# A change to a kernel

A Trainium2 kernel in raw Bass for eight cores. Each change is traced through the code before it is run; then its result is given, and at the end why.

## The inputs

From the reference program:

~~~python
kernel_name = 'mk_seq_preln_d1_jaxref_1024_004a15'
def setup_inputs(seed: int = 0):
    np.random.seed(seed)
    _w = jnp.asarray
    def _L0_attn_setup():
        import jax, jax.numpy as jnp
        import numpy as np
        key = jax.random.key(seed)
        ks = jax.random.split(key, 6)
        B, S, E, N, D = (2, 2048, 1024, 16, 64)
        x = jax.random.normal(ks[0], (B, S, E), dtype=jnp.float32)
        proj_weight = jax.random.normal(ks[1], (E, N, D), dtype=jnp.float32) / jnp.sqrt(float(E))
        attn_weight = jax.random.normal(ks[2], (N, D, D), dtype=jnp.float32) * 0.02
        value_weight = jax.random.normal(ks[3], (N, D, D), dtype=jnp.float32) * 0.02
        lim = 1.0 / np.sqrt(E)
        out_w = jax.random.uniform(ks[4], (E, E), dtype=jnp.float32, minval=-lim, maxval=lim)
        out_b = jax.random.uniform(ks[5], (E,), dtype=jnp.float32, minval=-lim, maxval=lim)
        return {'x': x, 'proj_weight': proj_weight, 'attn_weight': attn_weight, 'value_weight': value_weight, 'out_w': out_w, 'out_b': out_b}
    _L0_attn_in = _L0_attn_setup()
    def _L0_ffn_setup():
        import jax, jax.numpy as jnp
        import numpy as np
        HIDDEN = 1024
        INNER = 4096
        def _weight_quant(w):
            scale = 1.0 / jnp.clip(jnp.mean(jnp.abs(w)), 1e-05)
            wq = jnp.clip(jnp.round(w * scale), -1.0, 1.0) / scale
            return w + jax.lax.stop_gradient(wq - w)
        def _act_quant(x):
            scale = 127.0 / jnp.clip(jnp.max(jnp.abs(x), axis=-1, keepdims=True), 1e-05)
            xq = jnp.clip(jnp.round(x * scale), -128.0, 127.0) / scale
            return x + jax.lax.stop_gradient(xq - x)
        def _bitlinear(x, w):
            return jnp.einsum('bsi,oi->bso', _act_quant(x), _weight_quant(w))
        key = jax.random.key(seed)
        k0, k1, k2, k3 = jax.random.split(key, 4)
        x = jax.random.normal(k0, (4, 2048, HIDDEN), dtype=jnp.float32)
        w_gate = jax.random.normal(k1, (INNER, HIDDEN), dtype=jnp.float32) / np.sqrt(HIDDEN)
        w_up = jax.random.normal(k2, (INNER, HIDDEN), dtype=jnp.float32) / np.sqrt(HIDDEN)
        w_down = jax.random.normal(k3, (HIDDEN, INNER), dtype=jnp.float32) / np.sqrt(INNER)
        return {'x': x, 'w_gate': w_gate, 'w_up': w_up, 'w_down': w_down}
    _L0_ffn_in = _L0_ffn_setup()
    _d = {
        "L0_attn_x": _L0_attn_in["x"],
        "L0_attn_proj_weight": _L0_attn_in["proj_weight"],
        "L0_attn_attn_weight": _L0_attn_in["attn_weight"],
        "L0_attn_value_weight": _L0_attn_in["value_weight"],
        "L0_attn_out_w": _L0_attn_in["out_w"],
        "L0_attn_out_b": _L0_attn_in["out_b"],
        "L0_ffn_w_gate": _L0_ffn_in["w_gate"],
        "L0_ffn_w_up": _L0_ffn_in["w_up"],
        "L0_ffn_w_down": _L0_ffn_in["w_down"],
    }
    _x0 = _d["L0_attn_x"]
    _d["L0_attn_x"] = jax.random.normal(jax.random.fold_in(jax.random.key(seed), 1), (4, 4096, 1024), dtype=_x0.dtype)
    del _x0
    return _d
~~~

## The kernel

This version passes the check below. Parts that the changes do not touch are left out, as marked.

~~~python
import numpy as np
import concourse.bass as bass
import concourse.mybir as mybir
from concourse.bass_utils import run_bass_kernel_spmd
from contextlib import ExitStack
F32 = mybir.dt.float32
BF16 = mybir.dt.bfloat16
F16 = mybir.dt.float16
F8 = mybir.dt.float8e4
ALU = mybir.AluOpType
AFT = mybir.ActivationFunctionType
AX = mybir.AxisListType
M23 = 1.5 * 2.0**23
LAM = 64.0 / 63.0
QS = 63.0 / 4096
KQ = QS / 16
S, E = 4096, 1024
SEQ = 2048
INNER = 4096
NP = 8
NB = 8
NT = 32
NRC = 32
NBK = 32
NIT = NBK * NRC
NTT = SEQ // 128
NIB = INNER // 512
NCH = 24
BATCH = []
for _n in range(NBK):
    _it = _n * NRC
    for _k in range(12):
        BATCH.append((_it, 2 if _k % 3 == 2 else 3))
        _it += BATCH[-1][1]
NBT = len(BATCH)
FIRST = ([("q", 0, k) for k in range(4)] +
         [("mht", 0), ("vb", 7), ("mt", 0), ("mhb", 0), ("ws",), ("mb", 0)])
JOB_AT = {2: ("mht", 1), 5: ("mhb", 1)}
for _p in range(1, NP):
    _jobs = ([("q", _p, k) for k in range(4)] + [("mt", _p), ("mb", _p)] +
             [("v", _p, k) for k in range(8)])
    for _k, _j in enumerate(_jobs):
        JOB_AT[48 * (_p - 1) + 3 * (2 + _k) + 2] = _j
for _k in range(16):
    JOB_AT[48 * 7 + 3 * _k + 2] = ("w", _k // 2, _k % 2)
JOB_AT[53] = ("wd",)
JOB_NO = {j: i for i, j in enumerate(FIRST + [JOB_AT[t] for t in sorted(JOB_AT)])}
NPC = 18
CHUNKS = list(range(16, 24)) + list(range(16)) + [24, 25] + list(range(16, 24))
SIDE = [(j, i, w) for j, c in enumerate(CHUNKS) for i in range(2)
        for w in (("size",) if j < 8 else ("round", "sign") if c < NCH else ("split",))]
SIDE_AT = {3 * (_u * 123 // len(SIDE)) + 2: _x for _u, _x in enumerate(SIDE)}
LOAD_AT = {t + 1: (j + 1, i) for t, (j, i, w) in SIDE_AT.items()
           if w != "round" and j + 1 < len(CHUNKS)}
STORE_AT = {t + 1: CHUNKS[j] for t, (j, i, w) in SIDE_AT.items() if w == "sign" and i == 1}
PROJ_CHUNK = [24, 25] + list(range(16))
def size_step(u):
    return 2 + 20 * u // 13
def passes(s):
    return [u for u in range(2 * NPC) if size_step(u) == s]
def pieces_at(s):
    return [u for u in range(2 * NPC) if (size_step(u - 4) + 1 if u >= 4 else -1) == s]
def jobs_before(t):
    return len(FIRST) + sum(1 for u in JOB_AT if u < t)
def stores(s):
    return 4 if s % 8 < 2 else 2
def stored_before(s):
    return sum(stores(u) for u in range(min(s, 64)) if u % 4 == s % 4)
def tile_after(s):
    if s < 0 or s % 2:
        return None
    r = 4 * (s // 8 + 1) + (s % 8) // 2
    return r if r < NT else None
def build_program():
    nc = bass.Bass("TRN2", target_bir_lowering=False)
    x_full = nc.dram_tensor("x_full", [S, E], F32, kind="ExternalInput").ap()
    pw_h = nc.dram_tensor("pw", [E, E], F32, kind="ExternalInput").ap()
    awp_h = nc.dram_tensor("awp", [8 * 128, 64], F32, kind="ExternalInput").ap()
    vwt_h = nc.dram_tensor("vwt", [8 * 128, 64], F32, kind="ExternalInput").ap()
    owT_h = nc.dram_tensor("owT", [E, E], F32, kind="ExternalInput").ap()
    ob_h = nc.dram_tensor("ob", [1, E], F32, kind="ExternalInput").ap()
    wgT_h = nc.dram_tensor("wgT", [E, INNER], F32, kind="ExternalInput").ap()
    wuT_h = nc.dram_tensor("wuT", [E, INNER], F32, kind="ExternalInput").ap()
    wdT_h = nc.dram_tensor("wdT", [INNER, E], F32, kind="ExternalInput").ap()
    id32_h = nc.dram_tensor("id32", [128, 128], F32, kind="ExternalInput").ap()
    idbf_h = nc.dram_tensor("idbf", [128, 128], F16, kind="ExternalInput").ap()
    msk_h = nc.dram_tensor("msk", [8, 16], F32, kind="ExternalInput").ap()
    y_h = nc.dram_tensor("y", [SEQ, E], F32, kind="ExternalOutput").ap()
    h_d = nc.dram_tensor("h_d", [NP, 2, 2, 64, S], F16, kind="Internal").ap()
    at_d = nc.dram_tensor("at_d", [NTT, 128, NP, 2, 128], F16, kind="Internal").ap()
    rc_d = nc.dram_tensor("rc_d", [NBK, 2, 512], F32, kind="Internal").ap()
    wgq_h = nc.dram_tensor("wgq", [128, NIB, 8, 512], F8, kind="Internal").ap()
    wuq_h = nc.dram_tensor("wuq", [128, NIB, 8, 512], F8, kind="Internal").ap()
    wdq_h = nc.dram_tensor("wdq", [128, 32, E], F8, kind="Internal").ap()
    def w_chunk(c):
        if c < 8:
            return wgT_h[c * 128:(c + 1) * 128, :]
        if c < 16:
            return wuT_h[(c - 8) * 128:(c - 7) * 128, :]
        if c < 24:
            return wdT_h[(c - 16) * 512:(c - 15) * 512, :].rearrange("(t q) n -> q t n", q=128)
        return owT_h[(c - 24) * 512:(c - 23) * 512, :].rearrange("(t q) n -> q t n", q=128)
    es = ExitStack()
    sem = lambda n: es.enter_context(nc.semaphore(n))
    def alloc(st, n, s, d):
        return st.enter_context(nc.sbuf_tensor(n, s, d))
    def psum(st, n, d=F32, w=512):
        return st.enter_context(nc.psum_tensor(n, [128, w], d))
# ... lines 109 to 111 left out
    ones32 = alloc(es, "ones32", [128, 128], F32)
    onesb = alloc(es, "onesb", [128, 2, 32], BF16)
    msk = alloc(es, "msks", [8, 16], F32)
    eps_t = alloc(es, "eps_t", [128, 1], F32)
# ... lines 116 to 157 left out
    with ExitStack() as p2:
# ... lines 159 to 163 left out
        w32 = alloc(p2, "w32", [128, 3, 2, 1536], F32)
        wlo = alloc(p2, "wlo", [128, 3, 2, 1536], BF16)
        vv.append(alloc(p2, "vv1", [128, 2, NRC, 128], F16))
        qq.append(alloc(p2, "qq1", [128, 2, SEQ], F16))
# ... lines 168 to 170 left out
        ps = psum(p2, "ps", F32, 6 * 512)
        psm = psum(p2, "psm")
        av = psum(p2, "av")
    sums = rbc
# ... lines 175 to 220 left out
    def g_rows(j):
        return f_gT2 if j == NTT - 1 else f_gT
    vv32 = vv[0].rearrange("q h c n -> q (h c n)").bitcast(F32)
    hb32 = hb.bitcast(F32)
# ... lines 225 to 230 left out
    def bank(b):
        return ps[:, b * 512:(b + 1) * 512]
    def score(hx, m):
        o = hx * (3072 - 512 * m)
        return ps[:, o:o + m * 512]
    def raw_pw(u):
        return pw_in[u % 8][:, (u // 8) * 512:(u // 8) * 512 + 512]
    def x_row(i):
        return (xr if i % 4 < 2 else xr2)[:, i % 2, :]
    d_id = sem("d_id"); d_c = sem("d_c"); v_c = sem("v_c"); d_bd = sem("d_bd"); g_bd0 = sem("g_bd0")
    g_bd = sem("g_bd"); g_bq = sem("g_bq")
# ... lines 242 to 250 left out
    d_raw = [sem(f"d_raw{i}") for i in range(4)]; a_wa = sem("a_wa")
    v_as = sem("v_as"); v_mh = sem("v_mh"); t_ms = sem("t_ms"); v_ms = sem("v_ms")
    d_hb = [sem("d_hb0"), sem("d_hb1")]
    t_v0 = sem("t_v0"); v_v0 = sem("v_v0")
    t_s = sem("t_s"); a_e = sem("a_e"); v_wl = sem("v_wl"); t_av = sem("t_av")
    v_sm = sem("v_sm"); t_al = sem("t_al"); v_ae = sem("v_ae"); d_t = sem("d_t"); v_rc = sem("v_rc")
    d_rs = sem("d_rs"); d_rb = sem("d_rb"); v_at = sem("v_at")
    a_au = sem("a_au"); v_ah = sem("v_ah"); d_ah = sem("d_ah")
# ... lines 259 to 272 left out
    q_bank = [bank(2), bank(1), bank(3), bank(0)]
    job_bank = {("mht", 0): bank(0), ("mhb", 0): bank(1), ("mt", 0): bank(2), ("ws",): bank(0),
                ("mb", 0): bank(3), ("vb", 7): ps16[:, 1024:2048]}
    def turned(i, c):
        if c < 0:
            return 5 * i - 3 if i else 1
        return 5 * i + c + 3 if i < NTT - 1 else 5 * i + c + 2
    def job_out(j):
        return q_bank[j[2]] if j[:2] == ("q", 0) else job_bank.get(j, bank(3))
    def q_stage(p, k):
        if p:
            return qst
        return xa.bitcast(F16)[:, k, 0:1024].rearrange("q (l n) -> q l n", l=2)
    blk = es.enter_context(nc.Block())
    @blk.sync
    def _(sy):
        def load_x(r):
            if r >= 4:
                sy.wait_ge(v_ln, r - 3)
            sy.dma_start(out=xa[:, r % 4, :],
                         in_=x_full[r * 128:(r + 1) * 128, :]).then_inc(d_xa[r % 4], 16)
# ... lines 294 to 310 left out
        for s in range(-1, 64):
# ... lines 312 to 318 left out
            for u in pieces_at(s):
                c, i = PROJ_CHUNK[u // 2], u % 2
                if u >= 4:
                    sy.wait_ge(a_wa, u - 3)
                src = w_chunk(c)[:, 2048 * i:2048 * i + 2048] if c < 16 else w_chunk(c)[:, 2 * i:2 * i + 2, :]
                sy.dma_start(out=raw[u // 2 % 2][:, 2048 * i:2048 * i + 2048],
                             in_=src).then_inc(d_raw[u % 4], 16)
        def load_hb(p):
            sy.dma_start(out=hb[:, p % 2],
                         in_=h_d[p].rearrange("h l d s -> (l d) h s")).then_inc(d_hb[p % 2], 16)
        def load_piece(j, i):
            c, cp = CHUNKS[j], CHUNKS[j - 1] if j else None
            if cp is None:
                sy.wait_ge(a_wa, 2 * NPC)
            elif j <= 8:
                sy.wait_ge(a_wd, 2 * (j - 1) + i + 1)
            elif cp < NCH:
                sy.wait_ge(a_tq, 2 * cp + i + 1)
            else:
                sy.wait_ge(v_ow, 4 * (cp - NCH) + 2 * i + 2)
            o = slice(i * 2048, (i + 1) * 2048)
            src = w_chunk(c)[:, o] if c < 16 else w_chunk(c)[:, 2 * i:2 * i + 2, :]
            sy.dma_start(out=raw[0][:, o], in_=src).then_inc(d_rp[i], 16)
        def gather_sums(n):
            sy.wait_ge(v_sm, n + 1)
            for g in range(4):
                sy.dma_start(out=t16[:, 4 * g:4 * g + 4],
                             in_=sums[32 * g:32 * g + 1, :]).then_inc(d_t, 16)
        def spread_recips(n):
            sy.wait_ge(v_rc, n + 1)
            sy.dma_start(out=rc_d[n].rearrange("h (q c) -> q h c", c=4),
                         in_=rcp[:].rearrange("q (h c) -> q h c", h=2)
                         ).then_inc(d_rs, 16)
            sy.wait_ge(d_rs, 16 * (n + 1))
            for hx in range(2):
                sy.dma_start(out=rbc[64 * hx:64 * hx + 64, :],
                             in_=rc_d[n, hx:hx + 1, :].partition_broadcast(64)
                             ).then_inc(d_rb, 16)
        for i in range(2):
            load_piece(0, i)
        for t in range(NBT):
# ... lines 360 to 362 left out
            if n == 30 and bt == 0:
                sy.wait_ge(t_av, 48 * 7)
                sy.wait_ge(d_ah, 16 * 29)
                for i in range(2):
# ... lines 367 to 388 left out
        spread_recips(NBK - 1)
        sy.wait_ge(t_av, NBT)
        for ib in range(2, NIB):
            sy.dma_start(out=f_wu[:, ib], in_=wuq_h[:, ib]).then_inc(d_wu[ib], 16)
# ... lines 393 to 414 left out
    def _(gp):
        gp.memset(vwf[:], 0.0)
        gp.drain().then_inc(g_bd0, 1)
        gp.wait_ge(d_bd, 64)
        gp.tensor_copy(bdv[:, 0], vwf[:])
        gp.drain()
        gp.tensor_tensor(bdv[:, 1], vwf[:], bdv[:, 0], ALU.subtract)
        gp.drain().then_inc(g_bd, 1)
        def split_aw():
            gp.wait_ge(v_q2, 3)
            gp.tensor_scalar(bdq[:], awf[:], s12[:, 0:1], None, ALU.mult)
            gp.drain()
            gp.wait_ge(a_sq, 18)
            gp.tensor_scalar(awf[:], awf[:], s12[:, 1:2], None, ALU.mult)
            gp.drain()
            gp.tensor_tensor(bdq[:], awf[:], bdq[:], ALU.subtract)
            gp.drain().then_inc(g_bq, 1)
        def spread_q(p, k):
            gp.wait_ge(v_ms, JOB_NO["q", p, k] + 1)
            for hx in range(2):
                for l in range(2):
                    gp.dma_start(out=qq[p % 2][64 * l:64 * l + 64, hx, k * 512:(k + 1) * 512],
                                 in_=q_stage(p, k)[64 * hx:64 * hx + 64, l, :]).then_inc(d_qq, 16)
        for s in range(64):
            b, p = s // 8, s % 8
            cols = slice(b * 512, (b + 1) * 512)
            gp.wait_ge(v_hl, s + 1)
            for hx in range(2):
                src = hst[64 * hx:64 * hx + 64, s % 4]
                if p < 2:
                    for l in range(2):
                        gp.dma_start(out=hb[64 * l:64 * l + 64, p, hx, cols],
                                     in_=src[:, l, :]).then_inc(d_hs[s % 4], 16)
                else:
                    gp.dma_start(out=h_d[p, hx].rearrange("l d s -> d l s")[:, :, cols],
                                 in_=src).then_inc(d_hs[s % 4], 16)
            if s == 28:
                split_aw()
            if 57 <= s < 61:
                spread_q(0, s - 57)
        def store_ternary(c):
            m = c // 8
            gp.wait_ge(a_tq, 2 * c + 2)
            if c < 16:
                dst = (wgq_h, wuq_h)[m][:, :, c % 8, :]
                gp.dma_start(out=dst, in_=qb[:].rearrange("q (b n) -> q b n", n=512)
                             ).then_inc(o_wq, 16)
            else:
                t0 = 4 * (c - 16)
                gp.dma_start(out=wdq_h[:, t0:t0 + 4, :],
                             in_=qb[:].rearrange("q (b n) -> q b n", n=E)
                             ).then_inc(o_wq, 16)
        def store_rows(n):
            p, sc = n // 4, n % 4
            gp.wait_ge(v_ah, n + 1)
            gp.dma_start(out=at_d[4 * sc:4 * sc + 4, :, p].rearrange("t q l c -> q t (l c)"),
                         in_=ahl[:].rearrange("q t l c -> q t (l c)")
                         ).then_inc(d_ah, 16)
        def x_bias(i):
            gp.wait_ge(d_x[i % 4], 16 * (i // 4 + 1))
            gp.tensor_tensor(x_row(i), x_row(i), obb[:], ALU.add).then_inc(g_xb, 1)
        for t in range(NBT):
            n, bt = t // 12, t % 12
            if t - 1 in JOB_AT and JOB_AT[t - 1][0] == "q":
                spread_q(*JOB_AT[t - 1][1:])
            if n and bt == 10:
                store_rows(n - 1)
            if t in STORE_AT:
                store_ternary(STORE_AT[t])
            if t == 12 * (NBK - 1) + 9:
                gp.wait_ge(d_ob, 16)
                x_bias(0)
                x_bias(1)
        store_rows(NBK - 1)
        x_bias(2)
        x_bias(3)
# ... lines 491 to 497 left out
        for k in range(4):
            gp.wait_ge(d_y[k], 16 * (4 if k < 3 else 3))
        gp.wait_ge(d_yl, 32)
    @blk.tensor
    def _(te):
# ... lines 503 to 515 left out
        def turn_block(b, out):
            for i in range(8):
                o = b * 512 + (i % 4) * 128
                mm = te.transpose(out[:, i * 128:(i + 1) * 128], hb[:, 0, i // 4, o:o + 128], idb[:])
            return mm
        def job(kind, p=0, k=0, t=None):
            j = (kind, p, k)[:{"ws": 1, "wd": 1, "q": 3, "w": 3, "v": 3}.get(kind, 2)]
            if t is not None:
                te.wait_ge(a_e, 2 * t)
            elif kind == "q":
                te.wait_ge(a_ht, NT)
                te.wait_ge(v_lt, NT)
            elif kind != "ws":
                te.wait_ge(v_ms, JOB_NO[j])
            out = job_out(j)
            if kind == "q":
                if p == 0:
                    te.wait_ge(g_bq, 1)
                    if k == 3:
                        te.wait_ge(v_v0, 7)
                    te.wait_ge(d_hs[0], 16 * stored_before(28))
                elif k == 0 and p == 1:
                    te.wait_ge(d_hs[1], 16 * stored_before(61))
                elif k == 0:
                    te.wait_ge(d_hb[p % 2], 16 * (p // 2))
                for hx in range(2):
                    mm = te.matmul(out[64 * hx:64 * hx + 64, :], bdq[:, 2 * p + hx, :],
                                   hb[:, p % 2, hx, k * 512:(k + 1) * 512],
                                   start=True, stop=True, tile_position=(0, 64 * hx))
            elif kind == "v":
                for i in range(8):
                    rc = 8 * (k % 4) + i
                    mm = te.transpose(ps16[:, 3072 + 128 * i:3072 + 128 * (i + 1)],
                                      hb[:, p % 2, k // 4, rc * 128:(rc + 1) * 128], idb[:])
            elif kind == "vb":
                te.wait_ge(d_hs[0], 16 * stored_before(60))
                mm = turn_block(p, out)
            elif kind == "w":
                te.wait_ge(v_ow, 8)
                for i, (vl, o) in enumerate(((0, ow_hi), (0, ow_lo), (1, ow_hi))):
                    mm = te.matmul(out, bdv[:, vl, p, :], o[:, p, k * 512:(k + 1) * 512],
                                   start=(i == 0), stop=(i == 2))
            elif kind == "mt":
                te.wait_ge(v_ms, JOB_NO["q", p, 3] + 1)
                mm = te.transpose(out[0:4, 0:128], mq[:], id32[:])
            elif kind == "mb":
                mm = te.matmul(out[:, 0:8], ones32[0:4, :], mrhs[0:4, 0:8],
                               start=True, stop=True)
            elif kind == "ws":
                te.wait_ge(v_as, 1)
                mm = te.matmul(out[:, 0:2], ones32[:], asum3[:, 0:2], start=True, stop=True)
            elif kind == "wd":
                te.wait_ge(v_wd, 1)
                mm = te.matmul(out[:, 0:1], ones32[:], asum3[:, 2:3], start=True, stop=True)
            elif kind == "mht":
                te.wait_ge(v_mh, p + 1)
                mm = te.transpose(out[0:8, 0:128], mh[:], id32[:])
            else:
                mm = te.matmul(out[:, 0:16], ones32[0:8, :], mrhs[:], start=True, stop=True)
            mm.then_inc(t_ms, 1)
        def scores(t, hx):
            if t >= NBT:
                return
            it, m = BATCH[t]
            p, sc = it // 128, (it // 32) % 4
            if t % 48 == 0 and hx == 0:
                te.wait_ge(v_ms, JOB_NO["mb", p] + 1)
                te.wait_ge(d_qq, 256 * (p + 1))
            if t == 0:
                te.wait_ge(d_hs[0], 16 * stored_before(60))
            if t == 0 and hx:
                te.wait_ge(v_hl, 62)
            if t:
                te.wait_ge(a_e, 2 * t - 1 + hx)
            if hx and t - 1 in JOB_AT:
                te.wait_ge(v_ms, jobs_before(t))
            for i in range(m):
                rc = (it + i) % 32
                for g in range(4):
                    mm = te.matmul(score(hx, m)[32 * g:32 * g + 32, i * 512:(i + 1) * 512],
                                   hb[:, p % 2, hx, rc * 128 + 32 * g:rc * 128 + 32 * g + 32],
                                   qq[p % 2][:, hx, sc * 512:(sc + 1) * 512],
                                   start=True, stop=True, tile_position=(0, 32 * g))
            mm.then_inc(t_s, 1)
        te.wait_ge(d_id, 16)
        for r in range(4):
            transpose_tile(r)
        te.wait_ge(v_c, 1)
        te.wait_ge(v_q1, 1)
        te.matmul(ph[3][:, 0:1], ones32[:], sq1[:], start=True, stop=True).then_inc(t_q1, 1)
        for s in range(64):
            b, p = s // 8, s % 8
            if p == 0:
                te.wait_ge(a_ht, 4 * b + 4)
                te.wait_ge(v_lt, 4 * b + 4)
            if s >= 4:
                te.wait_ge(v_hl, s - 3)
            for j, (w, l) in enumerate(((pw_hi, lnT_hi), (pw_lo, lnT_lo))):
                for c in range(8):
                    if s == 0 and j == 0:
                        te.wait_ge(a_pw, c + 1)
                    if s == 0 and j == 1:
                        te.wait_ge(v_pw, c + 1)
                    if s == 4 and j == 0 and c == 0:
                        te.wait_ge(a_pw, 16)
                        te.wait_ge(v_pw, 16)
                    mm = te.matmul(ph[s % 4][:], w[:, c, p * 128:(p + 1) * 128],
                                   l[:, b % 2, c, :], start=(j == 0 and c == 0),
                                   stop=(j == 1 and c == 7))
            mm.then_inc(t_h, 1)
            if tile_after(s) is not None:
                if tile_after(s) == 16:
                    te.wait_ge(v_q2, 2)
                if p == 0:
                    te.wait_ge(v_v0, b)
                transpose_tile(tile_after(s))
            if p == 7 and b < 7:
                te.wait_ge(a_ht, min(4 * b + 7, NT))
                te.wait_ge(d_hs[0], 16 * stored_before(8 * b + 4))
                turn_block(b, pth[0]).then_inc(t_v0, 1)
            if s == 21:
                te.wait_ge(v_q2, 1)
                te.wait_ge(v_lt, 15)
                te.matmul(ptl32[:, 0:3], ones32[:], sq3[:], start=True, stop=True).then_inc(t_q2, 1)
            if 55 <= s < 59:
                job("q", 0, s - 55)
            elif s == 59:
                te.wait_ge(d_c, 32)
                job("mht", 0)
                job("vb", 7)
            elif s == 60:
                job("mt", 0)
                job("mhb", 0)
            elif s == 61:
                job("ws")
                job("mb", 0)
            elif s == 62:
                scores(0, 0)
        w16 = w32.bitcast(BF16)
        def value(it, w, vl, first=False, last=False):
            rc, v = it % 32, vv[(it // 128) % 2]
            for g in range(4):
                o = 64 * vl + 32 * (g % 2)
                mm = te.matmul(av[32 * g:32 * g + 32, :], v[:, g // 2, rc, o:o + 32],
                               w[g // 2], start=(first and rc == 0),
                               stop=(last and rc == 31), tile_position=(0, 32 * g))
            return mm
        def batch(t):
            n, its = t // 12, range(BATCH[t][0], sum(BATCH[t]))
            whi = [[w16[:, t % 3, hx, 1024 * i + 1:1024 * (i + 1):2] for hx in range(2)]
                   for i in range(len(its))]
            wl = [[wlo[:, t % 3, hx, 512 * i:512 * (i + 1)] for hx in range(2)]
                  for i in range(len(its))]
            if t == 0:
                te.wait_ge(v_hl, 64)
            if t % 12 == 0 and n:
                te.wait_ge(v_ae, n)
            if t % 48 == 0 and t:
                te.wait_ge(v_ms, JOB_NO["v", t // 48, 7] + 1)
            te.wait_ge(a_e, 2 * t + 2)
            for i, it in enumerate(its):
                value(it, whi[i], 0, first=True)
                value(it, whi[i], 1)
            scores(t + 2, 0)
            te.wait_ge(v_wl, 2 * t + 2)
            for i, it in enumerate(its):
                mm = value(it, wl[i], 0, last=True)
            if t % 12 == 11:
                mm.then_inc(t_al, 1)
            if t % 12 == 0 and n:
                te.wait_ge(v_sm, n)
            for i, it in enumerate(its):
                for g, w in enumerate((whi[i][0], wl[i][0], whi[i][1], wl[i][1])):
                    mm = te.matmul(psm[32 * g:32 * g + 32, :], onesb[:, g % 2, :], w,
                                   start=(it % 32 == 0), stop=(it % 32 == 31),
                                   tile_position=(0, 32 * g))
            mm.then_inc(t_av, 1)
        scores(0, 1)
        scores(1, 0)
        for t in range(NBT):
            scores(t + 1, 1)
            if t + 1 in JOB_AT:
                job(*JOB_AT[t + 1], t=t + 1)
            batch(t)
        def out_proj(i):
            te.wait_ge(d_atl[i % 2], 16 * (i // 2 + 1))
            for eh in range(2):
                if i == 0:
                    te.wait_ge(a_e, 2 * NBT)
                    te.wait_ge(v_ms, len(JOB_NO))
                    te.wait_ge(v_ow, 8)
                else:
                    te.wait_ge(f_x1, 2 * (i - 1) + eh + 1)
                    if i >= 3:
                        te.wait_ge(f_y, 2 * (i - 3) + eh + 1)
                for j, o in enumerate((ow_u, ow_l)):
                    for p in range(NP):
                        mm = te.matmul(pf_d[eh][:], atl[:, i % 2, p, j, :],
                                       o[:, p, eh * 512:(eh + 1) * 512],
                                       start=(j == 0 and p == 0), stop=(j == 1 and p == 7))
                mm.then_inc(f_op, 1)
        def turn_x(i):
            u = turned(i, -1) - 1
            te.wait_ge(f_xqd, i + 1)
            if u >= 2:
                te.wait_ge(a_tt, u - 1)
            for c in range(8):
                mm = te.transpose(pf_t[u % 2][:, c * 128:(c + 1) * 128],
                                  f_xq[:, c * 128:(c + 1) * 128], idbb[:])
            mm.then_inc(t_tt, 1)
        def turn_g(i, c):
            u = turned(i, c) - 1
            te.wait_ge(f_gqd, 4 * i + c + 1)
            te.wait_ge(a_tt, u - 1)
            for k in range(8 * c, 8 * c + 8):
                mm = te.transpose(pf_t[u % 2][:, (k % 8) * 128:(k % 8 + 1) * 128],
                                  f_gq[:, k * 128:(k + 1) * 128], idbb[:])
            mm.then_inc(t_tt, 1)
# ... lines 734 to 751 left out
        for i in range(NTT):
# ... lines 753 to 772 left out
            if i + 1 < NTT:
                turn_x(i + 1)
                if i:
                    down(i - 1, 0, range(32))
                    down(i - 1, 1, range(32))
                else:
                    out_proj(2)
                turn_g(i, 0)
# ... lines 781 to 784 left out
                turn_g(i, 3)
            else:
                down(i - 1, 0, range(32))
                turn_g(i, 0)
# ... lines 789 to 796 left out
    def _(ac):
        pw_sq = pw_hi.bitcast(BF16)
        def square_pw(u):
            k, o = u % 8, (u // 8) * 512
            ac.wait_ge(d_pw[u], 16)
            ac.activation(pw_sq[:, k, o:o + 512], raw_pw(u), AFT.Square,
                          scale=1.0 / E, accum_out=sqp[:, u:u + 1]).then_inc(a_sq, 1)
        def split_pw(u):
            k, o = u % 8, (u // 8) * 512
            ac.activation(pw_hi[:, k, o:o + 512], raw_pw(u), AFT.Copy, scale=gw[:, 0:1]).then_inc(a_pw, 1)
        def std(r):
            k = r % 2
            ac.wait_ge(v_var, r + 1)
            ac.activation(sd[:, k:k + 1], mv[:, k, 1:2], AFT.Sqrt, bias=eps64[:, 0:1],
                          scale=1.0 / 4096).then_inc(a_std, 1)
        def row_hi(r):
            k = r % 2
            ac.wait_ge(v_ln, r + 1)
            if r >= 2:
                ac.wait_ge(t_tr, r - 1)
            ac.activation(lhi[:, k, :], lnt[:, k, :], AFT.Copy, scale=1.0 / 64).then_inc(a_hi, 1)
        def tile_hi(r):
            b, t = r // 4, r % 4
            ac.wait_ge(t_tr, r + 1)
            ac.copy(lnT_hi[:, b % 2, :, t * 128:(t + 1) * 128],
                    pth[r % 2][:].rearrange("q (c n) -> q c n", n=128)).then_inc(a_ht, 1)
        def job_q(p, k):
            j = 4 * p + k
            ac.wait_ge(t_ms, JOB_NO["q", p, k] + 1)
            if p:
                ac.wait_ge(d_qq, 64 * j)
            else:
                ac.wait_ge(v_ln, NT)
            ac.activation(q_stage(p, k)[:, 0, :], job_out(("q", p, k)), AFT.Copy, scale=QS).then_inc(a_q, 1)
        def job_w(p, k):
            ac.wait_ge(t_ms, JOB_NO["w", p, k] + 1)
            ac.activation(ow_u[:, p, k * 512:(k + 1) * 512], bank(3), AFT.Copy,
                          scale=kv[:, 0:1]).then_inc(a_wf, 1)
        def rows_hi(n):
            ac.wait_ge(v_at, n + 1)
            if n:
                ac.wait_ge(d_ah, 16 * n)
            ac.activation(ahl[:, :, 0, :], at32[:].rearrange("q (t c) -> q t c", c=128), AFT.Copy,
                          scale=1.0 / 64).then_inc(a_au, 1)
        def exponential(t, hx):
            m = BATCH[t][1]
            p, sc = t // 48, t // 12 % 4
            if t % 48 == 0 and hx == 0:
                ac.wait_ge(v_ms, JOB_NO["mb", p] + 1)
            ac.wait_ge(t_s, 2 * t + hx + 1)
            if t >= 3:
                ac.wait_ge(t_av, t - 2)
            ac.activation(w32[:, t % 3, hx, 0:512 * m], score(hx, m), AFT.Exp,
                          bias=cb[:, p % 2, 2 * sc + hx:2 * sc + hx + 1],
                          scale=esc[:, 0:1]).then_inc(a_e, 1)
# ... lines 852 to 859 left out
                tile_hi(r - 1)
        tile_hi(3)
        for u in range(8, 16):
            square_pw(u)
        ac.wait_ge(v_q1, 2)
        ac.activation(rms1[:], ms1[:], AFT.Sqrt).then_inc(a_q1, 1)
        ac.wait_ge(v_q1, 3)
        for u in range(8):
            split_pw(u)
        std(4)
        for s in range(-1, 64):
            if tile_after(s + 1) is not None:
                row_hi(tile_after(s + 1))
            if s < 0:
                std(5)
                continue
            if s == 63:
                exponential(0, 0)
            ac.wait_ge(t_h, s + 1)
            if s >= 4:
                ac.wait_ge(d_hs[s % 4], 16 * stored_before(s))
            ac.copy(hst[:, s % 4, 0, :], ph[s % 4][:]).then_inc(a_hh, 1)
            if tile_after(s) is not None:
                tile_hi(tile_after(s))
            if s and tile_after(s + 2) is not None:
                std(tile_after(s + 2))
            if s < 2:
                for u in range(4 * s + 8, 4 * s + 12):
                    split_pw(u)
            elif s == 5:
                ac.wait_ge(d_bd, 64)
                ac.activation(junk[:], awf[:].rearrange("q n e -> q (n e)"), AFT.Square,
                              scale=2.0**-8.5, accum_out=sq3[:, 0:1]).then_inc(a_sq, 1)
                ac.drain()
                ac.activation(junk[:], vwf[:].rearrange("q n e -> q (n e)"), AFT.Square,
                              scale=2.0**-8, accum_out=sq3[:, 1:2]).then_inc(a_sq, 1)
            if 56 <= s < 60:
                job_q(0, s - 56)
            if s == 23:
                ac.wait_ge(v_q2, 2)
                ac.activation(rms3[:], ms3[:], AFT.Sqrt).then_inc(a_q2, 1)
            for u in passes(s):
                c, o = u // 2, (u % 2) * 2048
                ac.wait_ge(d_raw[u % 4], 16 * (u // 4 + 1))
                buf = raw[c % 2][:, o:o + 2048]
                if PROJ_CHUNK[c] >= NCH:
                    ac.activation(buf, buf, AFT.Square, scale=1.0 / E,
                                  accum_out=osq[:, u:u + 1]).then_inc(a_wa, 1)
                else:
                    ac.activation(buf, buf, AFT.Abs,
                                  accum_out=asum[:, u - 4:u - 3]).then_inc(a_wa, 1)
        for t in range(NBT):
            n, bt = t // 12, t % 12
            for hx in range(2):
                if t or hx:
                    exponential(t, hx)
            if t in JOB_AT and JOB_AT[t][0] == "q":
                job_q(*JOB_AT[t][1:])
            elif t in JOB_AT and JOB_AT[t][0] == "w":
                job_w(*JOB_AT[t][1:])
            if n and bt == 8:
                rows_hi(n - 1)
            if t in SIDE_AT:
                j, i, w = SIDE_AT[t]
                c, buf = CHUNKS[j], raw[0][:, i * 2048:(i + 1) * 2048]
                if w != "sign":
                    ac.wait_ge(d_rp[i], 16 * (j + 1))
                if w == "size":
                    u = 32 + 2 * j + i
                    ac.activation(buf, buf, AFT.Abs, accum_out=asum[:, u:u + 1]).then_inc(a_wd, 1)
                elif w == "round":
                    if c == 16 and i == 0:
                        ac.wait_ge(v_ms, JOB_NO["wd",] + 1)
                    ac.activation(buf, buf, AFT.Identity, bias=m23[:, 0:1],
                                  scale=sw[:, c // 8:c // 8 + 1]).then_inc(a_id, 1)
                elif w == "sign":
# ... lines 936 to 938 left out
                    ac.activation(qb[:, i * 2048:(i + 1) * 2048], buf, AFT.Sign,
                                  bias=m23[:, 1:2], scale=1.0,
                                  saturate=False).then_inc(a_tq, 1)
                else:
                    o = 4 * (c - NCH) + 2 * i
                    ac.activation(ow_hi[:, o:o + 2, :], buf.rearrange("q (t n) -> q t n", t=2),
                                  AFT.Copy).then_inc(a_ow, 1)
        def row_std(i):
            ac.wait_ge(f_var, i + 1)
            ac.activation(f_c[:, 0:1], f_mv[:, 1:2], AFT.Sqrt, bias=eps_t[:, 0:1],
                          scale=1.0).then_inc(f_std, 1)
        def out_x(i):
            u = turned(i, -1)
            ac.wait_ge(t_tt, u)
            ac.copy(f_xT[:, i % 2, :], pf_t[(u - 1) % 2][:]).then_inc(a_tt, 1)
        def out_g(i, c):
            u = turned(i, c)
            ac.wait_ge(t_tt, u)
            ac.copy(g_rows(i)[:, c * 1024:(c + 1) * 1024],
                    pf_t[(u - 1) % 2][:]).then_inc(a_tt, 1)
# ... lines 959 to 982 left out
    def _(v):
# ... lines 984 to 990 left out
        v.memset(m23[:, 1:2], -M23)
        v.memset(onesb[:, 0, :], 65.0 / 4096)
        v.memset(onesb[:, 1, :], 1.0 / 64)
        v.memset(ones32[:], 1.0)
        v.memset(mhp[:], 0.0)
        v.drain().then_inc(v_c, 1)
        def moments(r):
            k = r % 2
            v.wait_ge(d_xa[r % 4], 16 * (r // 4 + 1))
            v.bn_stats(bn[:, k, 0:6], xa[:, r % 4, 0:512])
            v.bn_stats(bn[:, k, 6:12], xa[:, r % 4, 512:1024])
            v.drain()
            v.bn_aggr(mv[:, k, :], bn[:, k, :])
            v.drain().then_inc(v_var, 1)
        def norm(r):
            k = r % 2
            v.wait_ge(a_std, r + 1)
            v.reciprocal(rs[:, k:k + 1], sd[:, k:k + 1])
            v.drain()
            if r >= 2:
                v.wait_ge(a_hi, r - 1)
            v.tensor_scalar(lnt[:, k, :], xa[:, r % 4, :], mv[:, k, 0:1], rs[:, k:k + 1],
                            ALU.subtract, ALU.mult)
            v.drain().then_inc(v_ln, 1)
        def max_h():
            v.drain()
            v.reduce_max(mh[:], mhp[:], axis=AX.X)
            v.drain().then_inc(v_mh, 1)
        def norm_lo(r):
            k = r % 2
            v.wait_ge(a_hi, r + 1)
            if r >= 2:
                v.wait_ge(t_tr, r - 1)
            v.scalar_tensor_tensor(llo[:, k, :], lhi[:, k, :], -63.0, lnt[:, k, :],
                                   ALU.mult, ALU.add).then_inc(v_lo, 1)
        def tile_lo(r):
            b, t = r // 4, r % 4
            v.wait_ge(t_tr, r + 1)
            v.tensor_copy(lnT_lo[:, b % 2, :, t * 128:(t + 1) * 128],
                          ptl[r % 2][:].rearrange("q (c n) -> q c n", n=128)).then_inc(v_lt, 1)
        def maxima(np_, bank):
            v.reduce_max(mx[0:np_, :], bank[0:np_, 0:128].rearrange("q (t d) -> q t d", t=2),
                         axis=AX.X)
            v.drain()
            mr = mrhs[0:np_, 0:2 * np_].rearrange("q (j t) -> q t j", t=2)
            mk = msk[0:np_, 0:2 * np_].rearrange("q (j t) -> q t j", t=2)
            for t in range(2):
                v.tensor_scalar(mr[:, t, :], mk[:, t, :], mx[0:np_, t:t + 1], None, ALU.mult)
        def split_pw(u):
            k, o = u % 8, (u // 8) * 512
            v.wait_ge(a_pw, u + 1)
            v.scalar_tensor_tensor(pw_lo[:, k, o:o + 512],
                                   raw_pw(u), gw[:, 1:2], pw_hi[:, k, o:o + 512],
                                   ALU.mult, ALU.subtract).then_inc(v_pw, 1)
        def block_out(b, out):
            return v.tensor_copy(vv[0][:, :, 4 * b:4 * b + 4, :],
                                 out.rearrange("q (h c n) -> q h c n", h=2, n=128))
        def scale_pw():
            v.wait_ge(a_sq, 16)
            v.reduce_sum(sq1[:], sqp[:], axis=AX.X)
            v.drain().then_inc(v_q1, 1)
            v.wait_ge(t_q1, 1)
            v.tensor_scalar(ms1[:], ph[3][:, 0:1], 1e-30, None, ALU.max)
            v.drain().then_inc(v_q1, 1)
            v.wait_ge(a_q1, 1)
            v.reciprocal(gw[:, 0:1], rms1[:])
            v.drain()
            v.tensor_scalar(gw[:, 1:2], gw[:, 0:1], LAM, None, ALU.mult)
            v.drain().then_inc(v_q1, 1)
        def scales():
# ... lines 1061 to 1074 left out
            v.drain().then_inc(v_q2, 1)
        def job(kind, p=0, k=0, t=None):
            j = (kind, p, k)[:{"ws": 1, "wd": 1, "q": 3, "w": 3, "v": 3}.get(kind, 2)]
            v.wait_ge(t_ms, JOB_NO[j] + 1)
            out = job_out(j)
            if kind == "w":
                v.wait_ge(a_wf, 2 * p + k + 1)
                v.scalar_tensor_tensor(ow_l[:, p, k * 512:(k + 1) * 512], out, kv[:, 1:2],
                                       ow_u[:, p, k * 512:(k + 1) * 512],
                                       ALU.mult, ALU.subtract)
            elif kind == "q":
                v.wait_ge(a_q, 4 * p + k + 1)
                two = q_stage(p, k)
                v.scalar_tensor_tensor(two[:, 1, :], two[:, 0, :], -64.0, out, ALU.mult, ALU.add)
                v.reduce_max(mq[:, k:k + 1], two[:, 0, :], axis=AX.X, apply_absolute_value=True)
            elif kind == "v":
                v.tensor_copy(vv[p % 2][:, k // 4, 8 * (k % 4):8 * (k % 4) + 8, :],
                              ps16[:, 3072:4096].rearrange("q (c n) -> q c n", n=128))
            elif kind == "vb":
                block_out(p, out)
            elif kind == "mt":
                maxima(4, out)
            elif kind == "mb":
                cbv = cb[:, p % 2, :].rearrange("q (s t) -> q s t", t=2)
                ov = out[:, 0:8].rearrange("q (s t) -> q s t", t=2)
                for hx in range(2):
                    v.tensor_scalar(cbv[:, :, hx], ov[:, :, hx],
                                    mhB[:, 2 * p + hx:2 * p + hx + 1], None, ALU.mult)
            elif kind == "ws":
                v.tensor_scalar(wbar[:, 0:2], out[:, 0:2], 1.0 / (E * INNER), 1e-5,
                                ALU.mult, ALU.max)
                v.drain()
                v.reciprocal(sw[:, 0:2], wbar[:, 0:2])
            elif kind == "wd":
                v.tensor_scalar(wbar[:, 2:3], out[:, 0:1], 1.0 / (E * INNER), 1e-5,
                                ALU.mult, ALU.max)
                v.drain()
                v.reciprocal(sw[:, 2:3], wbar[:, 2:3])
            elif kind == "mht":
                maxima(8, out)
            else:
                v.tensor_scalar(mhB[:], out[:, 0:16], nbs[:, 0:1], None, ALU.mult)
            v.drain().then_inc(v_ms, 1)
        moments(0)
        norm(0)
        for r in range(4):
            if r < 3:
                moments(r + 1)
            norm_lo(r)
            if r < 3:
                norm(r + 1)
            if r:
                tile_lo(r - 1)
        tile_lo(3)
        scale_pw()
        v.tensor_copy(idbb[:], idb[:])
        for u in range(8):
            split_pw(u)
        moments(4)
        norm(4)
        for s in range(-1, 64):
            if tile_after(s + 1) is not None:
                norm_lo(tile_after(s + 1))
            if s == 60:
                job("mht", 0)
                job("vb", 7)
            elif s == 61:
                v.wait_ge(a_wa, 2 * NPC)
                v.reduce_sum(asum3[:, 0:2], asum[:, 0:32].rearrange("q (m c) -> q m c", m=2), axis=AX.X)
                v.drain().then_inc(v_as, 1)
                job("mt", 0)
                job("mhb", 0)
            elif s == 62:
                job("ws")
                job("mb", 0)
            if s >= 0:
                b, p = s // 8, s % 8
                v.wait_ge(a_hh, s + 1)
                v.reduce_max(mhp[:, p, b:b + 1], hst[:, s % 4, 0, :], axis=AX.X,
                             apply_absolute_value=True)
                v.scalar_tensor_tensor(hst[:, s % 4, 1, :], hst[:, s % 4, 0, :], -63.0 / 64,
                                       ph[s % 4][:], ALU.mult, ALU.add).then_inc(v_hl, 1)
            if s % 8 == 7 and 0 < s < 63:
                v.wait_ge(t_v0, s // 8 + 1)
                block_out(s // 8, pth[0][:]).then_inc(v_v0, 1)
            if s in (0, 1):
                for u in range(4 * s + 8, 4 * s + 12):
                    split_pw(u)
            elif s == 19:
                v.wait_ge(a_wa, 4)
                v.wait_ge(a_sq, 18)
                v.reduce_sum(sq3[:, 2:3], osq[:], axis=AX.X)
                v.drain().then_inc(v_q2, 1)
            elif s == 22:
                v.wait_ge(t_q2, 1)
                v.tensor_scalar(ms3[:], ptl32[:, 0:3], 1e-30, None, ALU.max)
                v.drain().then_inc(v_q2, 1)
            elif s == 24:
                scales()
            if tile_after(s) is not None:
                tile_lo(tile_after(s))
            if tile_after(s + 2) is not None:
                norm(tile_after(s + 2))
            if tile_after(s + 3) is not None:
                moments(tile_after(s + 3))
            if s == 57:
                max_h()
            if 56 <= s < 60:
                job("q", 0, s - 56)
        w16 = w32.bitcast(BF16)
        def low(t, hx):
            m = BATCH[t][1]
            v.wait_ge(a_e, 2 * t + hx + 1)
            if t >= 3:
                v.wait_ge(t_av, t - 2)
            if t == 1 and hx == 0:
                for k in range(4):
                    v.wait_ge(d_hs[k], 16 * stored_before(64 + k))
            v.scalar_tensor_tensor(wlo[:, t % 3, hx, 0:512 * m],
                                   w16[:, t % 3, hx, 1:1024 * m:2], -65.0 / 64,
                                   w32[:, t % 3, hx, 0:512 * m],
                                   ALU.mult, ALU.add).then_inc(v_wl, 1)
        def sums_out(n):
            v.wait_ge(t_av, 12 * n + 12)
            v.tensor_copy(sums[:], psm[:]).then_inc(v_sm, 1)
        def recips(n):
            v.wait_ge(d_t, 64 * (n + 1))
            tv = t16[:].rearrange("q (h l c) -> q h l c", h=2, l=2)
            rv = rcp[:].rearrange("q (h c) -> q h c", h=2)
            v.tensor_tensor(rv, tv[:, :, 0, :], tv[:, :, 1, :], ALU.add)
            v.drain()
            v.reciprocal(rcp[:], rcp[:])
            v.drain().then_inc(v_rc, 1)
        def values_out(n):
            v.wait_ge(t_al, n + 1)
            v.tensor_copy(at32[:], av[:]).then_inc(v_ae, 1)
        def rows_lo(n):
            v.wait_ge(a_au, n + 1)
            v.scalar_tensor_tensor(ahl[:, :, 1, :], ahl[:, :, 0, :], -63.0,
                                   at32[:].rearrange("q (t c) -> q t c", c=128),
                                   ALU.mult, ALU.add).then_inc(v_ah, 1)
        def ow_low(c, i):
            v.wait_ge(a_ow, 2 * c + i // 2 + 1)
            v.tensor_tensor(ow_lo[:, 4 * c + i, :], raw[0][:, i * 1024:(i + 1) * 1024],
                            ow_hi[:, 4 * c + i, :], ALU.subtract).then_inc(v_ow, 1)
        def normed(n):
            v.wait_ge(d_rb, 32 * (n + 1))
            v.drain()
            v.tensor_tensor(at32[:], at32[:], rbc[:], ALU.mult).then_inc(v_at, 1)
        for t in range(NBT):
            n, bt = t // 12, t % 12
            early = t in JOB_AT and JOB_AT[t][0] != "q"
            if early:
                job(*JOB_AT[t])
            low(t, 0)
            if t in JOB_AT and not early:
                job(*JOB_AT[t])
            if n and bt == 0:
                values_out(n - 1)
# ... lines 1234 to 1252 left out
        def x_one(i):
            v.wait_ge(g_xb, i + 1)
            for eh in range(2):
                if i == 0 and eh == 1:
                    recips(NBK - 1)
                v.wait_ge(f_op, 2 * i + eh + 1)
                xd = x_row(i)[:, eh * 512:(eh + 1) * 512]
                v.scalar_tensor_tensor(xd, pf_d[eh][:], ko[:, 0:1], xd,
                                       ALU.mult, ALU.add).then_inc(f_x1, 1)
            v.drain()
        def stats(i):
            if i:
                v.wait_ge(f_std, i)
            xt = x_row(i)
            v.bn_stats(f_bn[:, 0:6], xt[:, 0:512])
            v.bn_stats(f_bn[:, 6:12], xt[:, 512:1024])
            v.drain()
            v.bn_aggr(f_mv[:], f_bn[:])
            v.drain().then_inc(f_var, 1)
            v.tensor_scalar(f_d[:], xt, f_mv[:, 0:1], None, ALU.subtract)
            v.drain()
            v.reduce_max(f_c[:, 1:2], f_d[:], axis=AX.X, apply_absolute_value=True)
# ... lines 1275 to 1294 left out
        def result(j):
            for eh in range(2):
                v.wait_ge(f_dn, 2 * j + eh + 1)
                xd = x_row(j)[:, eh * 512:(eh + 1) * 512]
                v.scalar_tensor_tensor(xd, pf_d[eh][:], f_fo[:, j % 2:j % 2 + 1], xd,
                                       ALU.mult, ALU.add).then_inc(f_y, 1)
# ... lines 1301 to 1384 left out
~~~

## The check

Each version is built for the chip and then run in the instruction-level simulator with its race detector on. The run must end, and the outputs must be finite and agree with the reference within bounds. A version can fail by a data race, a semaphore race, a deadlock, NaN or inf, wrong values, a read of memory that it has not written, or a refusal by the build. The simulator fills memory that was never written with NaN and refuses most reads of bytes that still belong to an earlier tile. The race detector takes semaphore waits and drains, with what follows from them, as order. Queue order serves between TensorE's matmuls and transposes, except in the row-tile case below; on another engine it does not order a compute instruction's write after an earlier compute instruction's read, whatever the distance. It also counts as data races, when nothing orders them, two engines on one PSUM bank and 32-partition quadrant, reads included; two matmuls from different row tiles of one tiling mode into one bank and quadrant; and two Pool instructions in which different Q7 cores both read or both write the same 16 partitions, the cores being counted from each operand's start partition. A wait on an engine's compute instruction covers its earlier compute instructions. Most reads of SBUF or PSUM bytes last written under another tensor's name are refused, padding included.

## Change 1, to the kernel above

~~~diff
--- before.py
+++ after.py
@@ -34,7 +34,7 @@
         _it += BATCH[-1][1]
 NBT = len(BATCH)
 FIRST = ([("q", 0, k) for k in range(4)] +
-         [("mht", 0), ("vb", 7), ("mt", 0), ("mhb", 0), ("ws",), ("mb", 0)])
+         [("mht", 0), ("mt", 0), ("mhb", 0), ("mb", 0), ("vb", 7), ("ws",)])
 JOB_AT = {2: ("mht", 1), 5: ("mhb", 1)}
 for _p in range(1, NP):
     _jobs = ([("q", _p, k) for k in range(4)] + [("mt", _p), ("mb", _p)] +
@@ -450,8 +450,9 @@
                                  in_=src).then_inc(d_hs[s % 4], 16)
             if s == 28:
                 split_aw()
-            if 57 <= s < 61:
-                spread_q(0, s - 57)
+            if s in (57, 58):
+                spread_q(0, 2 * (s - 57))
+                spread_q(0, 2 * (s - 57) + 1)
         def store_ternary(c):
             m = c // 8
             gp.wait_ge(a_tq, 2 * c + 2)
@@ -579,7 +580,7 @@
             it, m = BATCH[t]
             p, sc = it // 128, (it // 32) % 4
             if t % 48 == 0 and hx == 0:
-                te.wait_ge(v_ms, JOB_NO["mb", p] + 1)
+                te.wait_ge(v_ms, JOB_NO["mb", p] + 1 if p else len(FIRST))
                 te.wait_ge(d_qq, 256 * (p + 1))
             if t == 0:
                 te.wait_ge(d_hs[0], 16 * stored_before(60))
@@ -637,18 +638,20 @@
                 te.wait_ge(v_q2, 1)
                 te.wait_ge(v_lt, 15)
                 te.matmul(ptl32[:, 0:3], ones32[:], sq3[:], start=True, stop=True).then_inc(t_q2, 1)
-            if 55 <= s < 59:
-                job("q", 0, s - 55)
-            elif s == 59:
+            if s in (55, 56):
+                job("q", 0, 2 * (s - 55))
+                job("q", 0, 2 * (s - 55) + 1)
+            elif s == 58:
                 te.wait_ge(d_c, 32)
                 job("mht", 0)
+                job("mt", 0)
+            elif s == 59:
+                job("mhb", 0)
+            elif s == 60:
+                job("mb", 0)
                 job("vb", 7)
-            elif s == 60:
-                job("mt", 0)
-                job("mhb", 0)
             elif s == 61:
                 job("ws")
-                job("mb", 0)
             elif s == 62:
                 scores(0, 0)
         w16 = w32.bitcast(BF16)
@@ -660,6 +663,17 @@
                                w[g // 2], start=(first and rc == 0),
                                stop=(last and rc == 31), tile_position=(0, 32 * g))
             return mm
+        def row_sums(t):
+            its = range(BATCH[t][0], sum(BATCH[t]))
+            for i, it in enumerate(its):
+                for g in range(4):
+                    hx = g // 2
+                    w = (wlo[:, t % 3, hx, 512 * i:512 * (i + 1)] if g % 2 else
+                         w16[:, t % 3, hx, 1024 * i + 1:1024 * (i + 1):2])
+                    mm = te.matmul(psm[32 * g:32 * g + 32, :], onesb[:, g % 2, :], w,
+                                   start=(it % 32 == 0), stop=(it % 32 == 31),
+                                   tile_position=(0, 32 * g))
+            mm.then_inc(t_av, 1)
         def batch(t):
             n, its = t // 12, range(BATCH[t][0], sum(BATCH[t]))
             whi = [[w16[:, t % 3, hx, 1024 * i + 1:1024 * (i + 1):2] for hx in range(2)]
@@ -682,14 +696,12 @@
                 mm = value(it, wl[i], 0, last=True)
             if t % 12 == 11:
                 mm.then_inc(t_al, 1)
-            if t % 12 == 0 and n:
-                te.wait_ge(v_sm, n)
-            for i, it in enumerate(its):
-                for g, w in enumerate((whi[i][0], wl[i][0], whi[i][1], wl[i][1])):
-                    mm = te.matmul(psm[32 * g:32 * g + 32, :], onesb[:, g % 2, :], w,
-                                   start=(it % 32 == 0), stop=(it % 32 == 31),
-                                   tile_position=(0, 32 * g))
-            mm.then_inc(t_av, 1)
+            if t % 12 == 1:
+                if n:
+                    te.wait_ge(v_sm, n)
+                row_sums(t - 1)
+            if t % 12:
+                row_sums(t)
         scores(0, 1)
         scores(1, 0)
         for t in range(NBT):
@@ -893,8 +905,9 @@
                 ac.drain()
                 ac.activation(junk[:], vwf[:].rearrange("q n e -> q (n e)"), AFT.Square,
                               scale=2.0**-8, accum_out=sq3[:, 1:2]).then_inc(a_sq, 1)
-            if 56 <= s < 60:
-                job_q(0, s - 56)
+            if s in (56, 57):
+                job_q(0, 2 * (s - 56))
+                job_q(0, 2 * (s - 56) + 1)
             if s == 23:
                 ac.wait_ge(v_q2, 2)
                 ac.activation(rms3[:], ms3[:], AFT.Sqrt).then_inc(a_q2, 1)
@@ -1135,18 +1148,19 @@
         for s in range(-1, 64):
             if tile_after(s + 1) is not None:
                 norm_lo(tile_after(s + 1))
-            if s == 60:
+            if s == 59:
                 job("mht", 0)
+                job("mt", 0)
+            elif s == 60:
+                job("mhb", 0)
+            elif s == 61:
+                job("mb", 0)
                 job("vb", 7)
-            elif s == 61:
                 v.wait_ge(a_wa, 2 * NPC)
                 v.reduce_sum(asum3[:, 0:2], asum[:, 0:32].rearrange("q (m c) -> q m c", m=2), axis=AX.X)
                 v.drain().then_inc(v_as, 1)
-                job("mt", 0)
-                job("mhb", 0)
             elif s == 62:
                 job("ws")
-                job("mb", 0)
             if s >= 0:
                 b, p = s // 8, s % 8
                 v.wait_ge(a_hh, s + 1)
@@ -1179,8 +1193,9 @@
                 moments(tile_after(s + 3))
             if s == 57:
                 max_h()
-            if 56 <= s < 60:
-                job("q", 0, s - 56)
+            if s in (56, 57):
+                job("q", 0, 2 * (s - 56))
+                job("q", 0, 2 * (s - 56) + 1)
         w16 = w32.bitcast(BF16)
         def low(t, hx):
             m = BATCH[t][1]
~~~

### Trace

1. The hunks, in order.
- `FIRST`: new numbers are q0..q3 = 0..3, mht 4, mt 5, mhb 6, mb 7, vb 8, ws 9; the length stays 10.
- Pool: `spread_q(0, k)` moves to s = 57 (k 0, 1) and 58 (k 2, 3); touches `qq[0]`, `d_qq`.
- `scores`: for p = 0 the wait on `v_ms` becomes `len(FIRST)`.
- Tensor prologue: q0, q1 at s = 55; q2, q3 at 56; mht, mt at 58; mhb at 59; mb, vb at 60; ws at 61. Banks 0 to 3, `t_ms`.
- `row_sums` is new, and `batch` puts off the sums of batch 12n to batch 12n+1; `psm`, `t_av`, `v_sm`.
- Scalar: `job_q` pairs at s = 56, 57. Vector: q pairs at the tails of 56, 57; mht, mt at the head of 59; mhb at 60; mb, vb, asum at 61; ws at 62.

2. Do job numbers match issue order? Tensor issues q0 q1 q2 q3 mht mt mhb mb vb ws, and Vector runs the same list. `t_ms` and `v_ms` therefore count as `JOB_NO` says. Later numbers are unchanged, as `jobs_before` adds the same 10.

3. q1 directly follows q0 at s = 55, while Vector empties q0 only at the tail of 56. Does Tensor block on `v_ms`? In `job` the branch `elif kind == "q"` takes only `a_ht, NT` and `v_lt, NT`, so `te.wait_ge(v_ms, JOB_NO[j])` is skipped. Both waits are fed at s = 54: `tile_after(54)` is 28 + 3 = 31. The four q banks (2, 1, 3, 0) are distinct, so none overwrites another.

4. q3 at s = 56 waits `v_v0, 7`. Vector gives that at s = 55 after `t_v0` 7, which Tensor issues at s = 55 before its q jobs. Vector's step 55 needs `a_hh` 56 and thus `t_h` 56 only. No cycle. `hb` columns up to block 3 were stored by s = 24, inside `stored_before(28)`.

5. Which phase-1 banks lie under banks 0 to 3 is in left-out lines. The waits that guard them (`a_ht`, `v_lt`, `v_v0` for k = 3) stay in place. q1 moving to s = 55 puts it beside the block turn into `pth[0]`; the only q that takes the `v_v0` guard is k = 3, and `scores` needs `v_hl, 62` only for hx = 1, at columns from 1536. So bank 0 is the one shared with `pth[0]`, and bank 1 is clear once `a_ht` and `v_lt` are at NT.

6. Scalar at 56 waits `t_ms` 1 and 2 (Tensor s = 55), at 57 waits 3 and 4 (Tensor s = 56). It writes `xa` rows after `v_ln, NT`. Vector waits `a_q`. Pool at 57 waits `v_ms` 2 (Vector tail of 56), at 58 `v_ms` 4 (tail of 57). Neither depends on later Pool stores. `d_qq` still totals 16 increments of 16, i.e. 256.

7. Run the chain from 58. Tensor posts `t_h` 59, then mht waits `v_ms` 4 and `v_mh` 1; `max_h` stands at Vector's s = 57. mt waits `v_ms` 5. Vector reaches 59 after `a_hh` 59, which needs only `t_h` 59; it does mht (5), Tensor does mt, Vector mt (6). Tensor 59 posts `t_h` 60, mhb waits 6; Vector's head of 60 gives 7. Tensor 60: `t_h` 61, mb waits 7, vb waits 8. Vector's head of 61 follows its step 60 (`a_hh` 61) and does mb (8), vb (9), then `v_as`. Tensor 61: ws. Vector 62 gives 10. Tensor 62: `scores(0, 0)` waits 10. Every `t_h` precedes the jobs of its step, and `v_hl, s - 3` lags enough (s = 62 needs 59). It terminates.

8. Does asum block? It waits `a_wa` 36; `size_step(35)` = 2 + 700 // 13 = 55, so Scalar posts it by s = 55.

9. `mrhs` and `mx` are shared: mt overwrites `mrhs[0:4, 0:8]` before mhb multiplies `mrhs[:]`. Is that new? The old list ran mht, vb, mt, mhb, so mt's maxima stood there for mhb before as well; operand values are identical. The outcome only shifts the exponent bias for p = 0, which the row sums divide out. Each job ends in `v.drain()`, so the writes to `mx` follow mht's reads; mb reads after mhb on the same Tensor queue.

10. Job banks: mht on 0 after q3, mt on 2 after q0, mhb on 1 after q1, mb on 3 after q2, all past `v_ms` 4. vb on 1 follows mhb's exit (7). ws has no `v_ms` wait, but Tensor has already passed 8 for vb, so bank 0 is empty.

11. vb now follows `t_h` 61, so could Pool's s = 60 stores raise `d_hs[0]` while Tensor waits `16 * stored_before(60)`? Scalar waits exactly `ac.wait_ge(d_hs[s % 4], 16 * stored_before(s))` at s = 60 before `a_hh` 61, and `v_hl` 61 and Pool follow from it. The s = 60 increments start only after the value is reached. That order shuts the mixed-increment question.

12. mb is no longer last: `exponential(0, 0)` waits `v_ms` 8, enough for `cb`. Its `t_s` 1 comes from `scores(0, 0)`, which waited 10, so vb's `vv[0]` and ws are covered, and `d_qq` 256 covers the spread's reads of `xa`. The conditional parses as `(JOB_NO + 1) if p else 10`.

13. `row_sums` counts: per block 0 at 12n, 2 at 12n+1, 1 for each other batch: 12, and 384 in all, meeting `t_av, NBT`. Batch 0: no sums. Batch 1: sums(0), sums(1), `t_av` = 2. Batch 2: 3. Batch 12: none, 12; batch 13: 14. Batch 383 is 11 mod 12: 384.

14. Does the delay deadlock? In batch 13, `scores(15, 0)` waits `a_e` 29, so `exponential(14, 0)`, which needs `t_av` 12: present since batch 11. Batch 13's `v_wl` 28 needs `low(13)` and `t_av` 11. Exponential 15 needs 13, posted in batch 13; batch 14 needs it at `scores(16, 0)`, which comes later. No cycle.

15. Slot reuse: sums(12) reads slot 0 of `w16` and `wlo`; `exponential(15)` and `low(15)` wait `t_av` 13, posted after sums(12). The `w32` read by Vector's `low(12)` is before it too, through `v_wl` 28. Every t_av increment still follows its batch's value matmuls.

16. `psm`: sums(12n) now waits `v_sm, n` in batch 12n+1, and `sums_out(n-1)` needs `t_av` 12n, reached in batch 12n-1. Start falls on it % 32 = 0 within sums(12n), issued before sums(12n+1). The Trainium skill's PSUM page states that a first matmul clears its own bank and quadrants; the four g take four quadrants, one row tile. Operand pairing g to (hx, hi/lo) matches the old tuple. `av` keeps `v_ae, n`.

17. Left out: the sync lines around t = 360, Vector's lines placing `sums_out`, and part of `scales`. Printed waits on `t_av` at multiples of 12 see no change. No fault is found; the riskiest new access is vb's read of `hb` at s = 60, closed by Scalar's `d_hs` wait, with slot reuse second, closed by `t_av, t - 2`. The forecast is a pass.

Verdict before the run: it passes the check (chance of passing: 90 in 100).

### Result

The version passed the check. It also gave the right result on a Trainium2 chip.

## Why change 1 passed

A near version failed with a data race:

~~~text
PsumBankConflict: PSUM bank conflict (core 0): DVE READ(ps) and the earlier PE WRITE(ps) both use PSUM bank 0, partitions 0-31, and nothing orders them: the earlier instruction is PE instruction #1600 and engine DVE is only synchronized with PE instructions through #1583.
Prior Instruction I-3203 :  PE Matmult out=[dt.float32@ps_set:[[3072, 32], [1, 512]]] in=[dt.float16@qq0_set:[[4096, 128], [1, 512]], dt.float16@hb_set:[[16384, 128], [1, 32]]] start_tensor_calc=True stop_tensor_calc=True tile_size=(128, 32) tile_position=(0, 0) 
[cut]
~~~

From that version to this one:

~~~diff
--- before.py
+++ after.py
@@ -581,5 +581,5 @@
             p, sc = it // 128, (it // 32) % 4
             if t % 48 == 0 and hx == 0:
-                te.wait_ge(v_ms, JOB_NO["mb", p] + 1)
+                te.wait_ge(v_ms, JOB_NO["mb", p] + 1 if p else len(FIRST))
                 te.wait_ge(d_qq, 256 * (p + 1))
             if t == 0:
~~~

The easiest break is the end of the prologue. `FIRST` now ends with `("vb", 7), ("ws",)` after `("mb", 0)`, so the number of mb is 7 and no longer the last. `scores(0, 0)` writes `ps[:, 0:1536]`, banks 0, 1 and 2. When mb is done, Vector may still have to read ws out of bank 0. Its read of vb out of bank 1 is ordered in any case: ws's matmul waits for `v_as`, which Vector raises after vb, and `scores(0, 0)` follows ws on the Tensor queue.

The line that keeps it right is `te.wait_ge(v_ms, JOB_NO["mb", p] + 1 if p else len(FIRST))`. For p = 0 it waits for 10, the count that follows Vector's ws read and its `v.drain()`.

The near version waited for `JOB_NO["mb", p] + 1`, which is 8, with ws possibly still unread. Its message names a PE write of `qq0` times `hb` at bank 0, partitions 0-31, a score matmul, and a DVE read of `ps` that nothing orders after it. The message does not name the DVE instruction, but ws's `out[:, 0:2]` is the only printed prologue read of bank 0 of `ps` by Vector that a count of 8 does not cover. In the old order mb came last, so the same wait gave 10.

The deciding rule is the check's: two engines on one PSUM bank and quadrant need an order, reads included. The message applies it, and the PSUM skill page says the hardware raises an error for it.

The trace in hindsight. The forecast was right. Step 12 decided it: `scores(0, 0)` waited 10, so ws is covered; but it did not name bank 0, and step 17 ranked vb's `hb` read as riskiest instead.

Two details are false. Step 4, "`a_hh` 56 and thus `t_h` 56 only": Scalar also waits `d_hs[s % 4]` and Vector also waits `t_v0` 7. Step 7, "`a_hh` 59, which needs only `t_h` 59": Scalar has also passed `t_ms` 4 in `job_q` and waits `d_hs[s % 4]`. Neither cycle conclusion changes.

Step 5 rested on left-out bank lines ("bank 0 is the one shared with `pth[0]`"). The pass does not show that layout, but it settles for the simulator that neither the moved q jobs nor the deferred `psm` sums conflict, and the chip run gave the right result.

To carry over. When jobs that share PSUM banks are reordered, recheck each wait that names one job as the last, and confirm that it still covers every reader of the banks that the next matmul overwrites.
